# A change to a kernel

A Trainium2 kernel in raw Bass. Each change is traced through the code before it is run; then its result is given, and at the end why.

## The inputs

From the reference program:

~~~python
kernel_name = 'mk_gnn_resnorm_d4_gnn_r8_03eb74'
~~~

The reference program's inputs, by name, type and shape:

~~~text
x: float32 [1250, 1024]
src: int32 [21250]
dst: int32 [21250]
edge_type_8: int32 [21250]
L0_gnn_W: float32 [1024, 1024]
L0_gnn_b: float32 [1024]
L1_gnn_W_self0: float32 [1024, 1024]
L1_gnn_W_neigh0: float32 [1024, 1024]
L1_gnn_b0: float32 [1024]
L1_gnn_W_self1: float32 [1024, 1024]
L1_gnn_W_neigh1: float32 [1024, 1024]
L1_gnn_b1: float32 [1024]
L2_gnn_rms_w: float32 [1024]
L2_gnn_W_down: float32 [1024, 256]
L2_gnn_Wl: float32 [256, 256]
L2_gnn_Wr: float32 [256, 256]
L2_gnn_att: float32 [4, 64]
L2_gnn_W_up: float32 [256, 1024]
L3_gnn_weight: float32 [8, 1024, 1024]
L3_gnn_root: float32 [1024, 1024]
L3_gnn_bias: float32 [1024]
L3_gnn_w_gate: float32 [2048, 1024]
L3_gnn_b_gate: float32 [1024]
~~~

## The kernel

This version passes the check below. Parts that the changes do not touch are left out, as marked.

~~~python
from contextlib import ExitStack
import concourse.bass as bass
from concourse import mybir
F32 = mybir.dt.float32
F32R = mybir.dt.float32r
F16 = mybir.dt.float16
I32 = mybir.dt.int32
U16 = mybir.dt.uint16
ALU = mybir.AluOpType
ACT = mybir.ActivationFunctionType
AX = mybir.AxisListType
N = 1250
D = 1024
NT = 10
EP = 128
ET = 167
E_LAST = 41
NREL = 8
ROWS = [128] * 9 + [98]
CH = [(0, 418), (418, 416), (834, 416)]
TPAD = 1280
LN_EPS = 1e-5
RMS_EPS = 1e-6
NEG = -3.0e38
XS = 1024.0
WHOLE = 1.5 * 2.0 ** 23
KB = 1024
# ... lines 28 to 34 stand in the diff
YS = 56.0
BH = 2 * NBR
NS, NU = 16, 4
NSLAB = 12
X_LOADS = [("x", 7), *(("w", k) for k in range(8)), *(("x", p) for p in range(6, -1, -1))]
HS = 1024 * YS
NMX = 48
FOLD = [range(4 * n - 4, 4 * n) if 0 < n < 3 else range(8 + 104 * (n - 3) // 14, 8 + 104 * (n - 2) // 14) if 2 < n < 17 else range(0)
        for n in range(20)]
ONE_HOT = [range(0, E_LAST), range(E_LAST, 85), range(85, 129), range(129, ET)]
TALL = [NT] * BH
def behind(t):
    return min(max(int((t - 6) / (4.3 * NB)), 0), LAST_B)
SPLIT_SLAB = [behind(0 if q < NS else 52.5 * (q // 8 - 1) + 5.3 * (q % 8 // 2 + 1) + 3) for q in range(16 * NBR)]
COUNTED = [range(t, min(t + 14, ET)) for t in range(0, ET, 14)]
GROUPS, GT = 51, 4
TILES = GROUPS * GT
NPAD = TILES * 128
FAR = 1 << 20
SOON = 112
NGB, NUB, NYB, NOH, NZX, NLW = 6, 5, 3, 4, 3, 4
LATE_SET = (0, 0, 0, 0, 1, 0)
BESIDE_BUILD = {3: 0, 4: 1, 5: 2, 6: 3}
# ... lines 58 to 66 left out
class Signal:
    counted = False
    def __init__(self, h, step=1):
        self.h, self.step, self.n, self.at, self.total = h, step, 0, {}, 0
    def tick(self, *key):
        self.n += self.step
        self.at[key] = self.n
        return self.h, self.step
    def __call__(self, *key):
        return self.h, self.at[key] if Signal.counted else self.at.get(key, 0)
    def now(self):
        return self.h, self.n
class Banks:
# ... lines 80 to 90 left out
    def empty(self, *key):
        return self.out[self.former[key]] if Signal.counted else self.out[None]
    def at(self, *key):
        return self.tiles[self.of.get(key, 0)]
    def taken_out(self, signal, *key):
        h, step = signal.tick("bank", *key)
        self.out[key] = signal.now()
        return h, step
# ... lines 99 to 101 left out
    def wait_ge(self, h, v):
        if v > self.seen.get(h, 0):
            self.seen[h] = v
            self.e.wait_ge(h, v)
# ... lines 106 to 113 left out
def dedupe_groups(t0, n):
    return [list(range(g, min(g + 4, t0 + n))) for g in range(t0, t0 + n, 4)]
SPANS = [(0, 6), (6, 17), *((t0, min(t0 + 17, ET)) for t0 in range(17, ET, 17))]
SPAN_OF = [span for span in SPANS for t in range(*span)]
DUP0 = [[(ts, slice(t0, t1) if ts[-1] == t1 - 1 else None) for ts in dedupe_groups(t0, t1 - t0)] for t0, t1 in SPANS]
SPANS_FIRST = len(SPANS) - 3
def program(nc, x, xt, src, dst, ety, w0, b0, ws0, wn0, bb0, ws1, wn1, bb1, rmsw, wdown, wl, wr, att, wup, wupt,
            wslab, wroot, bias, wgx, wgu, bgate, out):
    ctx = ExitStack()
    with ctx:
        def at(name, shape, dt, kb):
            return nc.alloc_sbuf_tensor_at(name, shape, dt, offset=BASE + int(kb * KB))
        def dram(name, shape, dt=F32):
            return nc.dram_tensor(name, shape, dt, kind="Internal").ap()
        T0 = [dram(f"T0_{i}", (TPAD, N), U16) for i in range(3)]
# ... lines 129 to 135 left out
        EM = dram("EM", (TPAD, N * 4))
# ... lines 137 to 146 left out
        def steps(name):
            s = Signal(ctx.enter_context(nc.semaphore(name)))
            signals.append(s)
            return s
        def landed(name):
            s = Signal(ctx.enter_context(nc.semaphore(name)), 16)
            signals.append(s)
            return s
        P, V, A, G = steps("tensor_done"), steps("vector_done"), steps("scalar_done"), steps("gpsimd_done")
        edges, types, t0_fill0, b_in = landed("edges"), landed("types"), landed("t0_fill0"), landed("b_in")
        paced = [landed(f"paced{i}") for i in range(2)]
# ... lines 158 to 161 left out
        oh_in, rows_y = [landed(f"oh_in{i}") for i in range(NOH)], [landed(f"rows_y{i}") for i in range(NGB)]
        slab_in, bd_out = [landed(f"slab_in{i}") for i in range(NSLAB // 3)], landed("bd_out")
        x_in, x1_out = [landed(f"x_in{i}") for i in range(NX)], [landed(f"x1_out{i}") for i in range(NX)]
        w_in, t_out = [landed(f"w_in{i}") for i in range(2)], [landed(f"t_out{i}") for i in range(5)]
        t_in, h_in = [landed(f"t_in{i}") for i in range(5)], [landed(f"h_in{i}") for i in range(NL)]
        z_in, x2_out = [landed(f"z_in{i}") for i in range(NZ)], [landed(f"x2_out{i}") for i in range(NZ)]
        rf_in, vf_out = [landed(f"rf_in{i}") for i in range(6)], [landed(f"vf_out{i}") for i in range(3)]
        up_in = landed("up_in")
        ww_in = [[landed(f"ww_in{layer}{i}") for i in range(2)] for layer in range(2)]
        wd_in, wlr_in, xl_out, ed_out = landed("wd_in"), landed("wlr_in"), landed("xl_out"), landed("ed_out")
        slab_w, u_out = [landed(f"slab_w{i}") for i in range(6)], [landed(f"u_out{i}") for i in range(NU)]
        u_in, v_in = [landed(f"u_in{i}") for i in range(NUB)], [landed(f"v_in{i}") for i in range(2)]
        y_out, x3_out = [landed(f"y_out{i}") for i in range(NYB)], [landed(f"x3_out{i}") for i in range(2)]
        rows_in, em_put = [landed(f"rows_in{i}") for i in range(NG)], landed("em_put")
        dg_in = landed("dg_in")
        em_in = [landed(f"em_in{i}") for i in range(3)]
        wu_in, x2_in, bg_in = landed("wu_in"), landed("x2_in"), landed("bg_in")
        sx_in = landed("sx_in")
        late_in, zx_out = [landed(f"late_in{i}") for i in range(NLW)], [landed(f"zx_out{i}") for i in range(NZX)]
        xr_in = [landed(f"xr_in{i}") for i in range(3)]
        zx_in, out_put = [landed(f"zx_in{i}") for i in range(3)], [landed(f"out_put{i}") for i in range(3)]
        pairs = [ctx.enter_context(nc.psum_tensor(f"ps{i}", [128, 1024], F32)) for i in range(4)]
        psum = Banks([pairs[i // 2][:, 512 * (i % 2):512 * (i % 2) + 512] for i in range(8)], P.h)
# ... lines 185 to 191 stand in the diff
        times = at("times", [EP, ET], U16, 16.4375)
        adr = at("adr", [EP, 2, ET], I32, 10.375)
        cg = at("cg", [EP, ET], F32, 9)
        dg = at("dg", [128, NT], F32, 17.96875)
        ef = at("ef", [EP, 3, ET], F32, 11.75)
        key = at("key", [EP, 2, ET], F32, 13.75)
        dup = at("dup", [EP, 2, ET], F32, 15.125)
        tt = [at(f"tt{i}", [128, 256], F32, 11.75 + i) for i in range(5)]
        trash_i = at("trash_i", [128, 2], I32, 17.5)
        trash = at("trash", [128, 2], F32, 17.53125)
        onesf = at("onesf", [128, 2], F32, 17.59375)
        rw = at("rw", [128, 8], F32, 17.625)
        brel = at("brel", [128, 8], F32, 17.65625)
        bg = at("bg", [128, 8], F32, 17.6875)
        ident16 = at("ident16", [128, 128], F16, 17.71875)
        deg = at("deg", [128, 10], F32, 17.96875)
        dis = at("dis", [128, 10], F32, 18.03125)
        dinv = at("dinv", [128, 10], F32, 18.09375)
        rms = at("rms", [128, 10], F32, 18.15625)
        t10 = at("t10", [128, 10], F32, 18.21875)
        mvb = at("mvb", [128, NT, 2], F32, 18.28125)
        rsd = at("rsd", [128, NT], F32, 18.375)
# ... lines 214 to 231 left out
        slab = [at(f"slab{i}", [128, N], U16, O + 80 + 2.5 * i) for i in range(NSLAB)]
        step_i = at("step_i", [128, 64], I32, 1)
        step = at("step", [128, 64], F32, 1.25)
        own = at("own", [128, 4], F32, 2.84375)
# ... lines 236 to 257 left out
        dgp = at("dgp", [128, NT, 4], F32, O + 143.75)
# ... lines 259 to 335 left out
        which = [at(f"which{i}", [128, GT, 128], F16, 1 + i) for i in range(2)]
# ... lines 337 to 356 left out
        def tensor(pe):
# ... lines 358 to 367 left out
            def equal_keys(n, ts, room=5):
# ... lines 369 to 372 left out
                for m, t in enumerate(ts):
                    o = ps[0:EP, EP * m:EP * m + EP]
                    pe.matmul(o, ends16[:, 1, t:t + 1].broadcast_to([EP, EP]), nodes16[0:EP, 0:EP], start=True, stop=False)
                    i = pe.matmul(o, ends16[:, 0, t:t + 1].broadcast_to([EP, EP]), ident16[0:EP, 0:EP], start=False, stop=True)
                i.then_inc(*P.tick("eq", n, ts[0]))
            def degrees(c):
                if c == 0:
                    psum.take("degs", b=4)
                    w.wait_ge(*psum.empty("degs"))
                w.wait_ge(*V("oh", c))
                for m, t in enumerate(ONE_HOT[c]):
                    r = EP if c == 0 else EP - 1
                    i = pe.matmul(psum.at("degs")[0:32, 0:40], ohb[0:r, m, :], oha[0:r, m, :], start=(t == 0),
                                  stop=(t == ET - 1))
                i.then_inc(*P.tick("degs", c))
# ... lines 388 to 395 left out
            def project(n):
# ... lines 397 to 401 left out
                w.wait_ge(*paced[m % 2]("load", m))
                w.wait_ge(*paced[(m - 1) % 2]("load", m - 1))
# ... lines 404 to 411 left out
                        ps = psum.take("fold", g, m, b=5 + (2 * g + m) % 3)
                        w.wait_ge(*psum.empty("fold", g, m))
                    ps, t = psum.at("fold", g, m), sf[q % 6]
                    pe.matmul(ps[:, :], ups[:, 0, k, c], t[:, 0, :], start=(k == 0), stop=False)
                    pe.matmul(ps[:, :], ups[:, 0, k, c], t[:, 1, :], start=False, stop=False)
                    i = pe.matmul(ps[:, :], ups[:, 1, k, c], t[:, 0, :], start=False, stop=(k == 7))
                    if k == 7:
                        i.then_inc(*P.tick("fold", g, m))
                    elif m == 1:
                        i.then_inc(*P.tick("sf", q))
                if k == 7:
                    P.at["sf", q] = P.n
            for groups in DUP0[:SPANS_FIRST]:
                for ts, _ in groups:
                    equal_keys(0, ts)
            ps = psum.take("wmean", n=5)
            w.wait_ge(*up_in("up"))
            w.wait_ge(*psum.empty("wmean"))
            sum_of(ps[:, 0:256], [(onesf[:, 0:1].broadcast_to([128, 128]), upt[:, k, :]) for k in range(8)]).then_inc(*P.tick("wmean"))
            for n in range(20):
                project(n)
                if n < 3:
                    for ts, _ in DUP0[SPANS_FIRST + n]:
# ... lines 435 to 443 stand in the diff
                    pe.matmul(ps[:, 0:40], spread[:, :], dct[:, :], start=True, stop=True).then_inc(*P.tick("dega"))
                for q in FOLD[n]:
                    fold(q)
            def turn_rows(stage, i, tile):
                r = ROWS[i]
                for h in range(2):
                    ps = psum.take(stage, i, h)
                    w.wait_ge(*psum.empty(stage, i, h))
                    turn(ps, [(ps[:, 128 * m:128 * m + r], tile[0:r, 512 * h + 128 * m:512 * h + 128 * m + 128],
                               ident[0:r, 0:r]) for m in range(4)]).then_inc(*P.tick(stage, i, h))
            def first_layer(i, j, k):
                r = ROWS[i]
                ps = psum.at("z", i, j)
                for q, y in enumerate((yhi, ylo)):
                    ins = pe.matmul(ps[0:r, :], bp[0:ROWS[k], k, 128 * i:128 * i + r],
                                    y[0:ROWS[k], k, 512 * j:512 * j + 512], start=(k == 0 and q == 0),
                                    stop=(k == NT - 1 and q == 1))
                if k == NT - 1:
                    ins.then_inc(*P.tick("z", i, j))
            for i in range(4):
                for j in range(2):
                    psum.take("z", i, j)
            for k in range(NT):
# ... lines 467 to 478 left out
            def spread_weights(layer):
# ... lines 480 to 482 left out
                pe.matmul(ps[:, 0:2], wl_[0:2, layer, 2:3].broadcast_to([2, 128]), ident[0:2, 0:2], start=True, stop=True).then_inc(
# ... lines 484 to 519 left out
            for layer in range(2):
                for q in range(4):
# ... lines 522 to 540 left out
                    if layer == 0 and q == 1:
# ... lines 542 to 544 left out
                        pe.matmul(ps[:, 0:NBR], smx[0:NBR, NREL:].broadcast_to([NBR, 128]), ident[0:NBR, 0:NBR], start=True,
                                  stop=True).then_inc(*P.tick("bsc"))
                    if layer == 0 and q == 1:
# ... lines 548 to 551 left out
                        pe.matmul(ps[:, 16:16 + NT], onesf[:, 0:1].broadcast_to([128, 128]), rtot[:, :], start=True,
# ... lines 553 to 562 left out
                    if layer == 1 and q == 2:
# ... lines 564 to 566 left out
                        pe.matmul(ps[:, 0:1], wdm[0:1, 1:2].broadcast_to([1, 128]), ident[0:1, 0:1], start=True,
# ... lines 568 to 710 left out
            pe.matmul(ps[:, 0:3], smx[0:3, NREL:].broadcast_to([3, 128]), ident[0:3, 0:3], start=True,
# ... lines 712 to 768 left out
        def rsqrt(dve, w, y, v, t, *key):
            w.wait_ge(*A("sqrt", *key))
            dve.reciprocal(y, y).then_inc(*V.tick())
            w.wait_ge(*V.now())
            dve.tensor_tensor(t, v, y, ALU.mult).then_inc(*V.tick())
            w.wait_ge(*V.now())
            dve.tensor_tensor(t, t, y, ALU.mult).then_inc(*V.tick())
            w.wait_ge(*V.now())
            dve.tensor_scalar(out=t, in0=t, scalar1=-0.5, scalar2=1.5, op0=ALU.mult, op1=ALU.add).then_inc(*V.tick())
            w.wait_ge(*V.now())
            dve.tensor_tensor(y, y, t, ALU.mult).then_inc(*V.tick("rsqrt", *key))
        def rstd(dve, w, stage, i0, i1):
# ... lines 781 to 783 left out
            rsqrt(dve, w, rsd[:, i0:i1], vpe[:, i0:i1], nmr[:, i0:i1], stage, i0)
# ... lines 785 to 790 left out
        def vector(dve):
# ... lines 792 to 839 left out
            def low_fold(q):
# ... lines 841 to 843 left out
                dve.tensor_reduce(out=wmx[:, q:q + 1], in_=rf[q % 6][:, :], axis=AX.X, op=ALU.max,
# ... lines 845 to 867 left out
            def cell_hot(c):
                t0, n = COUNTED[c][0], len(COUNTED[c])
                if c == 0:
                    w.wait_ge(*t0_fill0("t0"))
                    w.wait_ge(*paced[0]("t0", 1))
                    w.wait_ge(*paced[1]("t0", 2))
# ... lines 874 to 877 left out
                for to, v, width in ((cell_a, key, 128), (cell_b, cnt, 80)):
                    dve.tensor_tensor(to[:, 0:n, :], v[:, 1, t0:t0 + n, None].broadcast_to([EP, n, width]),
                                      wide[:, None, 0:width].broadcast_to([EP, n, width]), ALU.is_equal).then_inc(
# ... lines 881 to 887 left out
            def sources():
                dve.tensor_reduce(out=own[:, :], in_=ident[:, :].rearrange("p (m b) -> p m b", m=4), axis=AX.X,
                                  op=ALU.add).then_inc(*V.tick())
                dve.tensor_copy(spread[:, :].rearrange("p (m b) -> p m b", m=4),
                                ident[0:32, None, 0:32].broadcast_to([32, 4, 32])).then_inc(*V.tick())
# ... lines 893 to 899 left out
                w.wait_ge(*V.now())
                dve.tensor_scalar(out=sab[:, 1, :], in0=sab[:, 1, :], scalar1=WHOLE, scalar2=None, op0=ALU.subtract).then_inc(
                    *V.tick())
                w.wait_ge(*V.now())
                dve.scalar_tensor_tensor(out=sab[:, 0, :], in0=sab[:, 1, :], scalar=-32.0, in1=sab[:, 0, :], op0=ALU.mult,
                                         op1=ALU.add).then_inc(*V.tick())
            def one_hot(c):
                t0, n = ONE_HOT[c][0], len(ONE_HOT[c])
                if c > 0:
                    w.wait_ge(*P("degs", c - 1))
                w.wait_ge(*V.now())
                for to, m, width in ((oha, 1, 40), (ohb, 0, 32)):
                    dve.tensor_tensor(to[:, 0:n, :], sab[:, m, t0:t0 + n, None].broadcast_to([EP, n, width]),
                                      step[:, None, 0:width].broadcast_to([EP, n, width]), ALU.is_equal).then_inc(
                        *V.tick("oh", c))
            def largest_piece(layer, j):
                w.wait_ge(*ww_in[layer][j % 2](j))
                dve.tensor_reduce(out=wm[layer][:, j:j + 1], in_=ww_[layer][j % 2][:, :, :], axis=AX.XY, op=ALU.max,
                                  apply_absolute_value=True).then_inc(*V.tick("wm", layer, j))
            def largest_of(layer):
                w.wait_ge(*V.now())
                dve.tensor_reduce(out=wl_[:, layer, 0:2], in_=wm[layer][:, :].rearrange("p (n j) -> p n j", n=2), axis=AX.X,
                                  op=ALU.max).then_inc(*V.tick("wl", layer))
# ... lines 923 to 929 stand in the diff
            w.wait_ge(*P("wmean"))
            dve.tensor_scalar(out=wmean[:, :], in0=psum.at("wmean")[:, 0:256], scalar1=1.0 / D, scalar2=None,
                              op0=ALU.mult).then_inc(*psum.taken_out(V, "wmean"))
            w.wait_ge(*V.now())
            dve.tensor_tensor(upt[:, :, :], upt[:, :, :], wmean[:, None, :].broadcast_to([128, 8, 256]),
                              ALU.subtract).then_inc(*V.tick("upt"))
            cells()
            def low_y(i):
                r = ROWS[i]
                for j in range(2):
                    c = slice(512 * j, 512 * j + 512)
                    w.wait_ge(*A("yhi", i, j))
                    dve.scalar_tensor_tensor(out=ylo[0:r, i, c], in0=yraw[0:r, i, c], scalar=dis[0:r, i:i + 1],
                                             in1=yhi[0:r, i, c].bitcast(F32), op0=ALU.mult,
                                             op1=ALU.subtract).then_inc(*V.tick("y", i, j))
            def add_slabs(k):
                r, s0, s1 = ROWS[k], slab[3 * k % NSLAB], slab[(3 * k + 1) % NSLAB]
                w.wait_ge(*slab_in[k % (NSLAB // 3)](k))
                dve.tensor_tensor(s0[0:r, :], s0[0:r, :], s1[0:r, :], ALU.add).then_inc(*V.tick("slab1", k))
            def whole_slab(k):
                r, s0, s2 = ROWS[k], slab[3 * k % NSLAB], slab[(3 * k + 2) % NSLAB]
                w.wait_ge(*V("slab1", k))
                if k == 1:
                    w.wait_ge(*P("fold", 2 * NFR - 1, 1))
                if k == 4:
                    for f in vf_out:
                        w.wait_ge(*f("last"))
                if k == 8:
                    w.wait_ge(*ct_out("ct"))
                dve.scalar_tensor_tensor(out=bp[0:r, k, :], in0=s0[0:r, :], scalar=1.0, in1=s2[0:r, :], op0=ALU.mult,
                                         op1=ALU.add, accum_out=dinv[0:r, k:k + 1]).then_inc(*V.tick("slab02", k))
                w.wait_ge(*V.now())
                blk = bp[0:r, k, 128 * k:128 * k + r]
                dve.tensor_tensor(blk, blk.bitcast(F32), ident[0:r, 0:r], ALU.add).then_inc(*V.tick("bp", k))
            for n in range(20):
                if n == 1:
                    w.wait_ge(*A("ups"))
                    dve.tensor_tensor(ups[:, 1, :, :], upt[:, :, :], ups[:, 0, :, :].bitcast(F32), ALU.subtract).then_inc(
                        *V.tick("ups"))
                for q in FOLD[n]:
                    low_fold(q)
                if n == 17:
                    w.wait_ge(*V.now())
                    dve.tensor_reduce(out=smx[:, 0:NBR], in_=wmx[:, :].rearrange("p (r q) -> p r q", r=NBR), axis=AX.X,
                                      op=ALU.max).then_inc(*V.tick("wmx"))
                    w.wait_ge(*V.now())
                    largest_of(0)
# ... lines 977 to 982 stand in the diff
                    for ts, columns in DUP0[SPANS_FIRST + n]:
                        equal_keys(0, ts, columns)
                if 2 <= n < 10:
                    for j in (2 * n - 4, 2 * n - 3):
                        largest_piece(0, j)
                if 2 <= n < 14:
                    cell_hot(n - 2)
                if n == 15:
# ... lines 991 to 1010 stand in the diff
                    add_slabs(k)
                    whole_slab(k)
                low_y(k)
            w.wait_ge(*V("bp", 9))
            dve.tensor_scalar(out=dinv[:, 0:9], in0=dinv[:, 0:9], scalar1=1.0, scalar2=None, op0=ALU.max).then_inc(*V.tick())
            dve.tensor_scalar(out=dinv[0:98, 9:10], in0=dinv[0:98, 9:10], scalar1=1.0, scalar2=None,
                              op0=ALU.max).then_inc(*V.tick())
            w.wait_ge(*V.now())
            dve.reciprocal(dinv[:, 0:9], dinv[:, 0:9]).then_inc(*V.tick())
            dve.reciprocal(dinv[0:98, 9:10], dinv[0:98, 9:10]).then_inc(*V.tick("dinv"))
            def turned_rows(stage, i):
                r = ROWS[i]
                for h in range(2):
                    pv = four(psum.at(stage, i, h), r)
                    s = (slice(None), slice(4 * h, 4 * h + 4), slice(128 * i, 128 * i + r))
                    w.wait_ge(*A(stage, i, h))
                    t = psum.taken_out(V, stage, i, h)
                    V.at[stage, i] = V.n
                    if stage in ("x2T", "x3T"):
                        to = (x16 if stage == "x2T" else x3t)
                        f, c = slice(4 * h, 4 * h + 4), slice(128 * i, 128 * i + r)
                        dve.scalar_tensor_tensor(out=to[:, f, 1, c], in0=pv, scalar=XS, in1=to[:, f, 0, c], op0=ALU.mult,
# ... lines 1033 to 1036 left out
            def largest_over_rows(layer):
                w.wait_ge(*P("wl", layer))
                dve.tensor_reduce(out=wl_[0:2, layer, 2:3], in_=psum.at("wl", layer)[0:2, 0:128], axis=AX.X, op=ALU.max).then_inc(
# ... lines 1040 to 1073 left out
            for i in range(NT):
                r, a = ROWS[i], i % NX
                w.wait_ge(*x_in[a](i))
                for j in range(2):
                    c = slice(512 * j, 512 * j + 512)
                    w.wait_ge(*P("z", i, j))
                    dve.scalar_tensor_tensor(out=zt[a][0:r, c], in0=psum.at("z", i, j)[0:r, :], scalar=dis[0:r, i:i + 1],
# ... lines 1081 to 1140 left out
            def edge_places(q, i):
# ... lines 1142 to 1160 left out
                elif (q, i) == (0, 3):
                    dve.tensor_tensor(member[:, :, :], e_bkt[:, None, :].broadcast_to([EP, NT, ET]),
                                      step[:, 0:NT, None].broadcast_to([EP, NT, ET]), ALU.is_equal).then_inc(*V.tick())
# ... lines 1164 to 1197 left out
                elif (q, i) == (1, 1):
                    w.wait_ge(*V.now())
                    dve.tensor_tensor(rank[:, :, :], rank[:, :, :], offs[:, :, None].broadcast_to([EP, NT, ET]), ALU.add).then_inc(
# ... lines 1201 to 1204 left out
                elif (q, i) == (1, 3):
                    w.wait_ge(*V.now())
                    dve.tensor_reduce(out=e_pos[:, :], in_=rank[:, :, :].rearrange("p i t -> p t i"), axis=AX.X, op=ALU.add).then_inc(
# ... lines 1208 to 1217 left out
                elif (q, i) == (1, 5):
                    dve.tensor_tensor(past[:, :, :], step[0:1, 0:GROUPS, None].broadcast_to([1, GROUPS, NT]),
                                      gend[0:1, None, :].broadcast_to([1, GROUPS, NT]), ALU.is_ge).then_inc(*V.tick())
                    w.wait_ge(*V.now())
                    dve.tensor_reduce(out=tile_f[:, :], in_=past[:, :, :], axis=AX.X, op=ALU.add).then_inc(*V.tick())
# ... lines 1223 to 1260 left out
            for layer in range(2):
# ... lines 1262 to 1266 left out
                for q in range(4):
# ... lines 1268 to 1284 left out
                    if layer == 0 and q == 0:
                        w.wait_ge(*P("bmx"))
                        dve.tensor_reduce(out=smx[0:NBR, NREL:], in_=psum.at("bmx")[0:NBR, 0:128], axis=AX.X, op=ALU.max).then_inc(
# ... lines 1288 to 1302 left out
                    for i in range(NT):
                        if layer == 0:
# ... lines 1305 to 1310 left out
                            if (q, i) == (1, 9):
                                w.wait_ge(*b_in("bb0"))
                                dve.tensor_reduce(out=wl_[:, 0, 3:4], in_=bc[:, :], axis=AX.X, op=ALU.max,
                                                  apply_absolute_value=True).then_inc(*V.tick())
                        else:
                            finish_outer(q, i)
                            if (q, i) == (0, 0):
                                w.wait_ge(*wd_in("wd"))
                                dve.tensor_tensor(wd[:, :, :], wd[:, :, :], rw[:, :, None].broadcast_to([128, 8, 256]),
                                                  ALU.mult).then_inc(*V.tick())
                            if (q, i) == (0, 2):
                                w.wait_ge(*V.now())
                                dve.tensor_reduce(out=wdm[:, 0:1], in_=wd[:, :, :], axis=AX.XY, op=ALU.max,
                                                  apply_absolute_value=True).then_inc(*V.tick("wdm"))
                            if (q, i) == (1, 0):
                                w.wait_ge(*P("wdm"))
                                dve.tensor_reduce(out=wdm[0:1, 1:2], in_=psum.at("wdm")[0:1, 0:128], axis=AX.X, op=ALU.max).then_inc(
# ... lines 1328 to 1348 left out
            dve.tensor_tensor(t10[:, :], rsd[:, :], rsd[:, :], ALU.mult).then_inc(*V.tick())
            w.wait_ge(*V.now())
            dve.tensor_tensor(t10[:, :], t10[:, :], mvb[:, :, 1], ALU.mult).then_inc(*V.tick())
            w.wait_ge(*V.now())
            dve.tensor_scalar(out=vpe[:, :], in0=t10[:, :], scalar1=RMS_EPS, scalar2=None, op0=ALU.add).then_inc(*V.tick("rmsv"))
            w.wait_ge(*V.now())
            w.wait_ge(*em_fill("em"))
            for i in range(NT):
                turned_rows("x2T", i)
                if i == 5:
                    rsqrt(dve, w, rms[:, :], vpe[:, :], t10[:, :], "rms")
# ... lines 1360 to 1388 left out
            for i0, i1 in ((0, 5), (5, 9), (9, 10)):
# ... lines 1390 to 1399 left out
                dve.tensor_tensor(zz_, zz_, atb[0:r, None, :].broadcast_to([r, m, 256]), ALU.mult).then_inc(*V.tick())
                w.wait_ge(*V.now())
                dve.tensor_reduce(out=ed[0:r, i0:i1, :].rearrange("p m h -> p (m h)"),
                                  in_=zz_.rearrange("p m (h d) -> p (m h) d", h=4), axis=AX.X, op=ALU.add).then_inc(*V.tick())
# ... lines 1404 to 1408 left out
                dve.tensor_tensor(ed[0:r, i0:i1, :], ed[0:r, i0:i1, :], dg[0:r, i0:i1, None].broadcast_to([r, m, 4]),
# ... lines 1410 to 1418 left out
            dve.tensor_reduce(out=yscale[:, 0:1], in_=sbw[:, 1, :], axis=AX.X, op=ALU.max).then_inc(*V.tick())
            def largest(j):
                w.wait_ge(*sx_in(j))
                dve.tensor_reduce(out=wmx2[:, j:j + 1], in_=sx[:, :], axis=AX.X, op=ALU.max,
# ... lines 1423 to 1426 left out
            for b, t0 in enumerate(range(0, ET, NB)):
                a, m = b % NG, min(NB, ET - t0)
                left, right, to = gl[a], gr[a], ee[:, t0:t0 + m, :].rearrange("p m h -> p (m h)")
# ... lines 1430 to 1440 left out
                dve.tensor_reduce(out=to, in_=left[:, 0:m, :].rearrange("p m (h d) -> p (m h) d", h=4), axis=AX.X,
# ... lines 1442 to 1444 left out
                dve.tensor_tensor(ee[:, t0:t0 + m, :], ee[:, t0:t0 + m, :], cg[:, t0:t0 + m, None].broadcast_to([EP, m, 4]),
# ... lines 1446 to 1452 left out
            dve.tensor_reduce(out=smx[:, 0:3], in_=wmx2[:, :].rearrange("p (r q) -> p r q", q=16), axis=AX.X,
                              op=ALU.max).then_inc(*V.tick("smx"))
            V.at["s8",] = V.n
            def maxima0(h):
                r = ROWS[0]
                w.wait_ge(*em_in[0](0))
                dve.tensor_reduce(out=mx[0:r, 0, h:h + 1], in_=eb[0][0:r, :, h], axis=AX.X, op=ALU.max,
                                  negate=True).then_inc(*V.tick("mx", 0, h))
            def maxima(i, part):
# ... lines 1462 to 1470 left out
                else:
# ... lines 1472 to 1478 left out
                    dve.tensor_reduce(out=mx[0:r, a, :], in_=m3[0:r, :, :].rearrange("p s h -> p h s"), axis=AX.X, op=ALU.max,
                                      negate=True).then_inc(*t)
            def normalise(i):
# ... lines 1482 to 1490 left out
                dve.tensor_tensor(gn[0:r, i, :].rearrange("p (h d) -> p h d", h=4), pv[:, :, 0:64],
                                  rd[0:r, a, :, None].broadcast_to([r, 4, 64]), ALU.mult).then_inc(*t)
# ... lines 1493 to 1551 left out
            dve.tensor_reduce(out=smx[0:3, NREL:], in_=psum.at("smx")[0:3, 0:128], axis=AX.X, op=ALU.max).then_inc(
# ... lines 1553 to 1681 left out
        def scalar(act):
# ... lines 1683 to 1705 left out
            act.dma_start(ei[EP - 1:EP, 1, 0:E_LAST], dst[whole:whole + E_LAST].rearrange("(p t) -> p t", p=1)).then_inc(
                *edges.tick())
            act.dma_start(ei[0:EP - 1, 2, :], ety[0:whole].rearrange("(p t) -> p t", t=ET)).then_inc(*types.tick())
            act.dma_start(ei[EP - 1:EP, 2, 0:E_LAST], ety[whole:whole + E_LAST].rearrange("(p t) -> p t", p=1)).then_inc(
                *types.tick("types"))
            w.wait_ge(*paced[0]("t0", 1))
            act.dma_start(upt[:, :, :], wupt).then_inc(*up_in.tick("up"))
            for q in range(5):
                load_fold(q)
            w.wait_ge(*V("upt"))
            copy(ups[:, 0, :, :], upt[:, :, :], "ups")
            for q in range(16 * NFR):
                if q >= 6:
                    w.wait_ge(*P("sf", q - 6))
                w.wait_ge(*rf_in[q % 6](q))
                copy(sf[q % 6][:, 0, :], rf[q % 6][:, :], "rf", q)
                if q + 5 < 16 * NFR:
                    load_fold(q + 5)
                if q % 8 == 3 and q > 8:
                    put_fold(q // 8 - 1)
            put_fold(2 * NFR - 1)
            for f in vf_out:
# ... lines 1728 to 1737 stand in the diff
                for h in range(2):
                    pv = four(psum.at(stage, i, h), r)
                    s = (slice(None), slice(4 * h, 4 * h + 4), slice(128 * i, 128 * i + r))
                    w.wait_ge(*P(stage, i, h))
                    if stage in ("x2T", "x3T"):
                        to = (x16 if stage == "x2T" else x3t)
                        act.mul(to[:, 4 * h:4 * h + 4, 0, 128 * i:128 * i + r], pv, XS).then_inc(*A.tick(stage, i, h))
                    elif split:
                        if stage == "hT":
                            w.wait_ge(*V("ssc", 1))
                        act.mul(xh16[s], pv, XS if stage == "xT" else ssc[:, 1, 2:3]).then_inc(*A.tick(stage, i, h))
                    else:
                        act.activation(xT[s], pv, ACT.Copy).then_inc(*psum.taken_out(A, stage, i, h))
                A.at[stage, i] = A.n
            for i in range(NT):
                r, a = ROWS[i], i % NX
                root_of(rsd[:, i:i + 1], vpe[:, i:i + 1], V("vpe", "rs1", i), "rs1", i)
                w.wait_ge(*V("rs1", i))
                act.activation(zt[a][0:r, :], zt[a][0:r, :], ACT.Identity, scale=rsd[0:r, i:i + 1],
                               bias=nmr[0:r, i:i + 1]).then_inc(*A.tick("x1", i))
                w.wait_ge(*A("x1", i))
                act.dma_start(X1[128 * i:128 * i + r, :], zt[a][0:r, :]).then_inc(*x1_out[a].tick(i))
# ... lines 1760 to 1803 left out
            def finish_inner(q, i):
                r, n = ROWS[i], NT * q + i
                a = n % 5
                w.wait_ge(*psum.out["so", 0, q, i] if Signal.counted else V.now())
# ... lines 1808 to 1827 left out
            def finish_outer(q, i):
                r, a = ROWS[i], (NT * q + i) % 5
                if q < 3:
                    w.wait_ge(*psum.out["so", 1, q, i] if Signal.counted else V.now())
# ... lines 1832 to 1914 left out
            for i in range(NT):
                r = ROWS[i]
                w.wait_ge(*psum.out["xlr", i] if Signal.counted else V.now())
# ... lines 1918 to 1954 left out
            for g in range(BH):
                for m in range(NT):
# ... lines 1957 to 1960 left out
                    if (g, m) == (BH - 1, 4):
                        act.activation(t10[:, 0:1], onesf[:, 0:1], ACT.Exp).then_inc(*A.tick())
# ... lines 1963 to 2126 left out
        def gpsimd(pool):
            w = Waits(pool)
            pool.memset(ei[:, :, :], 0).then_inc(*G.tick("ei"))
            pool.memset(zero_w[:, :], 0.0).then_inc(*G.tick("zero_w"))
# ... lines 2131 to 2133 left out
            pool.affine_select(out=ident[:, :], in_=ident[:, :], compare_op=ALU.not_equal, fill=1.0, base=0,
                               pattern=[[-1, 128]], channel_multiplier=1).then_inc(*G.tick())
            w.wait_ge(*G("lmask"))
            pool.affine_select(out=lmask[:, :], in_=lmask[:, :], compare_op=ALU.is_gt, fill=0.0, base=0,
                               pattern=[[-1, 128]], channel_multiplier=1).then_inc(*G.tick())
            pool.iota(step_i[:, :], pattern=[[1, 64]], base=0, channel_multiplier=0).then_inc(*G.tick())
            pool.iota(wide_i[:, :], pattern=[[1, 128]], base=0, channel_multiplier=0).then_inc(*G.tick())
            pool.iota(trash_i[:, 0:1], pattern=[[0, 1]], base=N * N, channel_multiplier=1).then_inc(*G.tick())
            pool.iota(trash_i[:, 1:2], pattern=[[0, 1]], base=NREL * N * N, channel_multiplier=1).then_inc(*G.tick())
            pool.memset(onesf[:, :], 1.0).then_inc(*G.tick("const"))
            def past_the_last(n, fill, key):
                w.wait_ge(*V(key))
                pool.affine_select(out=ef[:, n, :], in_=ef[:, n, :], compare_op=ALU.is_gt, fill=float(fill),
                                   base=ET * (EP - 1) + E_LAST, pattern=[[-1, ET]], channel_multiplier=-ET).then_inc(
                    *G.tick(key))
            past_the_last(1, N, "ef")
            def add_counts(table, n, t, bound):
                flat = table.rearrange("a b -> (a b)").rearrange("(c d) -> c d", d=1)
                return pool.indirect_dma_start(
                    out=flat, out_offset=bass.IndirectOffsetOnAxis(ap=adr[:, n, t:t + 1], axis=0),
                    in_=times[:, t:t + 1], in_offset=None, bounds_check=bound, oob_is_err=True, compute_op=ALU.add)
            for t, n in enumerate(ORDER):
                if n == 0:
                    w.wait_ge(*t0_fill0("t0"))
                else:
                    w.wait_ge(*paced[n - 1]("t0", n))
# ... lines 2160 to 2166 stand in the diff
            def share(t):
                if t >= 2:
                    w.wait_ge(*ct_in[t % 2](t - 2))
                pool.indirect_dma_start(
                    out=cnt[:, 1, t:t + 1], out_offset=None, in_=CT.rearrange("a b -> (a b)").rearrange("(c d) -> c d", d=1),
                    in_offset=bass.IndirectOffsetOnAxis(ap=adr[:, 1, t:t + 1], axis=0)).then_inc(*ct_in[t % 2].tick(t))
            def put_record(t):
                if t >= 2:
                    w.wait_ge(*pt_put[t % 2](t - 2))
                to, of = (place[:, t:t + 1], rec_i[:, t, :]) if t < SOON else (rest_i[:, t - SOON, 4:5], rest_i[:, t - SOON, 0:4])
                pool.indirect_dma_start(
                    out=PT, out_offset=bass.IndirectOffsetOnAxis(ap=to, axis=0), in_=of,
                    in_offset=None, bounds_check=NPAD - 1, oob_is_err=True).then_inc(*pt_put[t % 2].tick(t))
            def multiplicity(t):
                w.wait_ge(*bd_out("bd"))
                if t >= 2:
                    w.wait_ge(*cg_in[t % 2](t - 2))
                pool.indirect_dma_start(
                    out=cg[:, t:t + 1], out_offset=None, in_=BD.rearrange("a b -> (a b)").rearrange("(c d) -> c d", d=1),
                    in_offset=bass.IndirectOffsetOnAxis(ap=adr[:, 0, t:t + 1], axis=0)).then_inc(*cg_in[t % 2].tick(t))
            w.wait_ge(*ct_out("ct"))
            w.wait_ge(*V("cells"))
            for t in range(ET):
# ... lines 2190 to 2200 left out
            def put_logits(t):
# ... lines 2202 to 2204 left out
                pool.indirect_dma_start(
                    out=diag, out_offset=bass.IndirectOffsetOnAxis(ap=adr[:, 0, t:t + 1], axis=0),
                    in_=ee[:, t, :], in_offset=None, bounds_check=TPAD * N - 1, oob_is_err=True).then_inc(*em_put.tick("last"))
            w.wait_ge(*xl_out("last"))
            for t in range(ET):
# ... lines 2210 to 2212 left out
                for to, table, row in ((gl, XL, 0), (gr, XR, 1)):
                    pool.indirect_dma_start(
                        out=to[a][:, m, :], out_offset=None, in_=table,
                        in_offset=bass.IndirectOffsetOnAxis(ap=ei[:, row, t:t + 1], axis=0)).then_inc(
# ... lines 2217 to 2261 left out
            for t in range(TILES):
# ... lines 2263 to 2265 left out
                pool.indirect_dma_start(
                    out=yg[a][:, :], out_offset=None, in_=YD, in_offset=bass.IndirectOffsetOnAxis(ap=recs_i[:, t, 0:1], axis=0),
                    bounds_check=NREL * N - 1, oob_is_err=False).then_inc(*rows_y[a].tick(t))
            for i in range(NT):
                r = ROWS[i]
                w.wait_ge(*zx_in[i % 3](i))
                w.wait_ge(*bg_in("bgate"))
                pool.tensor_tensor(zr[i % 3][0:r, :], zr[i % 3][0:r, :], bgr[0:r, :], ALU.add).then_inc(*G.tick("zx", i))
                w.wait_ge(*A("tanh", i))
                w.wait_ge(*xr_in[i % 3](i))
                pool.tensor_tensor(th[i % 2][0:r, :], th[i % 2][0:r, :], xr[i % 3][0:r, :], ALU.subtract).then_inc(*G.tick("th", i))
        def sync(sp):
            w = Waits(sp)
            def fill(table, value, r0, r1):
                u = value.shape[1]
                n = (r1 - r0) // 128 * (table.shape[1] // u)
                return sp.dma_start(table[r0:r1, :].rearrange("(p a) (b f) -> p (a b) f", p=128, f=u),
                                    value[:, None, :].broadcast_to([128, n, u]), allow_slow_non_contiguous=False)
            def bias_rows(v):
                return sp.dma_start(bc[:, :], v.rearrange("(a n) -> a n", a=1).broadcast_to([128, D]))
            w.wait_ge(*G("ei"))
            whole = ET * (EP - 1)
            sp.dma_start(ei[0:EP - 1, 0, :], src[0:whole].rearrange("(p t) -> p t", t=ET)).then_inc(*edges.tick())
# ... lines 2289 to 2298 stand in the diff
                w.wait_ge(*s.now())
                to, of = (wt[:, k, :], w0[:, k, :]) if a == "w" else (xin[:, N * k:N * k + N], xt[:, N * k:N * k + N])
                sp.dma_start(to, of).then_inc(*s.tick("load", m))
                if (a, k) == ("w", 7):
                    bias_rows(b0).then_inc(*b_in.tick("b0"))
            def load_piece_of(layer, j):
                if j < 16:
                    if j < 2 and layer == 0:
                        w.wait_ge(*V("ups"))
                    elif j < 2:
                        w.wait_ge(*P("am", 9, 2))
                    else:
                        w.wait_ge(*V("wm", layer, j - 2))
                    sp.dma_start(ww_[layer][j % 2][:, :, :], sage_weights[layer][j // 8][j % 8]).then_inc(
                        *ww_in[layer][j % 2].tick(j))
            for j in range(16):
                load_piece_of(0, j)
            w.wait_ge(*V("shares"))
            sp.dma_start(CT, shares[:, :]).then_inc(*ct_out.tick("ct"))
            def load_x(i):
                sp.dma_start(zt[i % NX][0:ROWS[i], :], x[128 * i:128 * i + ROWS[i], :]).then_inc(*x_in[i % NX].tick(i))
            def load_next_x(i):
# ... lines 2321 to 2323 left out
            for u in range(30):
# ... lines 2325 to 2330 left out
                sp.dma_start(slab[u % NSLAB][0:ROWS[k], :], T0[n][128 * k:128 * k + ROWS[k], :]).then_inc(*slab_in[k % (NSLAB // 3)].tick(k))
# ... lines 2332 to 2343 left out
            def load_loops():
                w.wait_ge(*V("rsqrt", "dis"))
# ... lines 2346 to 2425 left out
            w.wait_ge(*psum.out["so", 0, 3, 9] if Signal.counted else V.now())
# ... lines 2427 to 2444 left out
            sp.dma_start(atb[:, :], att.rearrange("h d -> (h d)").rearrange("(a n) -> a n", a=1).broadcast_to(
# ... lines 2446 to 2508 left out
            sp.dma_start(bgr[:, :], bgate.rearrange("(a n) -> a n", a=1).broadcast_to([128, D])).then_inc(*bg_in.tick("bgate"))
# ... lines 2510 to 2591 left out
        def count_steps():
            Signal.counted = False
# ... lines 2594 to 2597 left out
            Signal.counted = True
# ... lines 2599 to 2620 left out
def kernel(**inputs):
# ... lines 2622 to 2626 left out
    for name in _INS:
# ... lines 2628 to 2630 left out
        if name == "x_t":
            a = np.concatenate([a[:, :, i:i + 128].reshape(128, -1) for i in range(0, N, 128)][::-1], axis=1)
# ... lines 2633 to 2648 left out
~~~

## The check

Each version is built for the chip and then run in the instruction-level simulator with its race detector on. The run must end, and the outputs must be finite and agree with the reference within bounds. A version can fail by a data race, a semaphore race, a deadlock, NaN or inf, wrong values, a read of memory that it has not written, or a refusal by the build. The simulator fills memory that was never written with NaN and refuses most reads of bytes that still belong to an earlier tile. The race detector takes semaphore waits and drains, with what follows from them, as order. Queue order serves between TensorE's matmuls and transposes, except in the row-tile case below; on another engine it does not order a compute instruction's write after an earlier compute instruction's read, whatever the distance. It also counts as data races, when nothing orders them, two engines on one PSUM bank and 32-partition quadrant, reads included; two matmuls from different row tiles of one tiling mode into one bank and quadrant; and two Pool instructions in which different Q7 cores both read or both write the same 16 partitions, the cores being counted from each operand's start partition. A wait on an engine's compute instruction covers its earlier compute instructions. Most reads of SBUF or PSUM bytes last written under another tensor's name are refused, padding included.

## Change 1, to the kernel above

~~~diff
--- before.py
+++ after.py
@@ -28,7 +28,7 @@
 BASE = 16512
 NX, NL, NZ, NB, NPT, LAG = 4, 4, 10, 3, 11, 5
 NG, LAST_B = 3, (ET - 1) // NB
-ORDER = ([0, 1, 0, 1] + [2, 1, 0] * ET)[:ET]
+ORDER = ([0, 0, 1, 0, 1] + [2, 1, 0] * ET)[:ET]
 TURN_D = (8, 9, 2, 3, 4, 5, 6, 7, 0, 1)
 NBR = 7
 NFR = NBR
@@ -185,7 +185,7 @@
         ident = at("ident", [128, 128], F32, 0)
         lmask = at("lmask", [128, 128], F32, 0.5)
         zero_w = at("zero_w", [128, N], F32, 200.46875)
-        zero_c = zero_w[:, 0:N // 2].bitcast(U16)
+        zero_c = zero_w[:, :].bitcast(U16)
         bc = at("bc", [128, D], F32, 3)
         ei = at("ei", [EP, 3, ET], I32, 7)
         cnt = at("cnt", [EP, 2, ET], F32, 9)
@@ -435,9 +435,9 @@
                         equal_keys(0, ts)
                 if 3 <= n < 15:
                     counts(n - 3)
-                if 15 <= n < 19:
-                    degrees(n - 15)
-                if n == 19:
+                if 14 <= n < 18:
+                    degrees(n - 14)
+                if n == 18:
                     ps = psum.take("dega", b=4)
                     w.wait_ge(*V("dct"))
                     w.wait_ge(*psum.empty("dega"))
@@ -923,7 +923,7 @@
             for n, groups in enumerate(DUP0[:SPANS_FIRST]):
                 for ts, columns in groups:
                     equal_keys(0, ts, columns)
-                if n == 1:
+                if n == 3:
                     w.wait_ge(*types("types"))
                     dve.tensor_copy(ef[:, 2, :], ei[:, 2, :]).then_inc(*V.tick("types"))
             dve.memset(mvb[:, :, :], 1.0).then_inc(*V.tick())
@@ -977,6 +977,7 @@
                 if n == 18:
                     add_slabs(0)
                 if n == 19:
+                    rsqrt(dve, w, dis[:, :], deg[:, :], t10[:, :], "dis")
                     whole_slab(0)
                 project(n)
                 if n < 3:
@@ -991,20 +992,22 @@
                     one_over_counts()
                 if n == 10:
                     sources()
-                if 14 <= n < 18:
-                    one_hot(n - 14)
-                if n == 18:
+                if 13 <= n < 17:
+                    one_hot(n - 13)
+                if n == 17:
                     w.wait_ge(*P("degs", 3))
                     dve.tensor_copy(dct[:, :], psum.at("degs")[0:32, 0:40]).then_inc(*psum.taken_out(V, "degs"))
                     V.at["dct",] = V.n
-            w.wait_ge(*P("dega"))
-            dve.tensor_tensor(dgp[:, :, :], psum.at("dega")[:, 0:40].rearrange("p (i m) -> p i m", m=4),
-                              own[:, None, :].broadcast_to([128, NT, 4]), ALU.mult).then_inc(*psum.taken_out(V, "dega"))
-            w.wait_ge(*V.now())
-            dve.tensor_reduce(out=deg[:, :], in_=dgp[:, :, :], axis=AX.X, op=ALU.add).then_inc(*V.tick())
-            w.wait_ge(*V.now())
-            dve.tensor_scalar(out=deg[:, :], in0=deg[:, :], scalar1=1.0, scalar2=None, op0=ALU.add).then_inc(*V.tick("deg"))
-            rsqrt(dve, w, dis[:, :], deg[:, :], t10[:, :], "dis")
+                if n == 18:
+                    w.wait_ge(*P("dega"))
+                    dve.tensor_tensor(dgp[:, :, :], psum.at("dega")[:, 0:40].rearrange("p (i m) -> p i m", m=4),
+                                      own[:, None, :].broadcast_to([128, NT, 4]), ALU.mult).then_inc(
+                        *psum.taken_out(V, "dega"))
+                    w.wait_ge(*V.now())
+                    dve.tensor_reduce(out=deg[:, :], in_=dgp[:, :, :], axis=AX.X, op=ALU.add).then_inc(*V.tick())
+                    w.wait_ge(*V.now())
+                    dve.tensor_scalar(out=deg[:, :], in0=deg[:, :], scalar1=1.0, scalar2=None, op0=ALU.add).then_inc(
+                        *V.tick("deg"))
             w.wait_ge(*V("rsqrt", "dis"))
             for k in range(NT):
                 if k > 0:
@@ -1728,10 +1731,12 @@
                 f.at["last",] = f.n
             root_of(dis[:, :], deg[:, :], V("deg"), "dis")
             w.wait_ge(*V("rsqrt", "dis"))
+            w.wait_ge(*P("y", 19))
             for i in range(NT):
                 r = ROWS[i]
                 for j in range(2):
                     c = slice(512 * j, 512 * j + 512)
+                    w.wait_ge(*psum.out["y", 2 * i + j] if Signal.counted else V.now())
                     act.mul(yhi[0:r, i, c], yraw[0:r, i, c], dis[0:r, i:i + 1]).then_inc(*A.tick("yhi", i, j))
             def turned_rows(stage, i, split):
                 r = ROWS[i]
@@ -2160,7 +2165,7 @@
                 w.wait_ge(*t0_add[n].now())
                 w.wait_ge(*V("adr", 0, SPAN_OF[t][1] - 1))
                 add_counts(T0[n], 0, t, TPAD * N - 1).then_inc(*t0_add[n].tick(t))
-                if t == 3:
+                if t == 6:
                     past_the_last(2, NREL, "types")
             for s in t0_add:
                 s.at["last",] = s.n
@@ -2289,10 +2294,10 @@
             sp.dma_start(ei[EP - 1:EP, 0, 0:E_LAST], src[whole:whole + E_LAST].rearrange("(p t) -> p t", p=1)).then_inc(
                 *edges.tick())
             w.wait_ge(*G("zero_w"))
-            fill(T0[0], zero_c, 0, TPAD).then_inc(*t0_fill0.tick("t0"))
+            fill(T0[0].rearrange("(a t) b -> a (t b)", t=2), zero_c, 0, TPAD // 2).then_inc(*t0_fill0.tick("t0"))
             w.wait_ge(edges.h, edges.total)
-            fill(T0[1], zero_c, 0, TPAD).then_inc(*paced[0].tick("t0", 1))
-            fill(T0[2], zero_c, 0, TPAD).then_inc(*paced[1].tick("t0", 2))
+            fill(T0[1].rearrange("(a t) b -> a (t b)", t=2), zero_c, 0, TPAD // 2).then_inc(*paced[0].tick("t0", 1))
+            fill(T0[2].rearrange("(a t) b -> a (t b)", t=2), zero_c, 0, TPAD // 2).then_inc(*paced[1].tick("t0", 2))
             sp.dma_start(BD[N:N + 1, :], zero_w[0:1, :]).then_inc(*bd_out.tick())
             for m, (a, k) in enumerate(X_LOADS):
                 s = paced[m % 2]
~~~

### Trace

1. Hunks in order.
   - `ORDER`: five leading entries `0,0,1,0,1`; it steers `T0`, `t0_add` and the Pool adds.
   - `zero_c`: all of `zero_w` as U16, 2500 wide instead of 1250.
   - Tensor loop: `degrees` moves from n=15..18 to n=14..17 and `dega` from 19 to 18 (PSUM bank 4).
   - Vector: the `types` copy moves from span 1 to span 3.
   - Vector n=19: `rsqrt` for `dis` is placed before `whole_slab(0)`.
   - Vector loop: `one_hot` moves to n=13..16, `dct` to 17, the `deg` computation to 18.
   - Scalar: adds waits on `P("y", 19)` and `psum.out["y", 2 * i + j]`.
   - Pool: `past_the_last(2, ...)` moves from t==3 to t==6.
   - Sync: the three `T0` fills use a paired-row view.

2. `ORDER`. t=0 adds into T0[0] after `t0_fill0`. t=1 is table 0 again and waits `t0_add[0].now()`, the full count of t=0. t=2 is table 1 and waits `paced[0]`. t=5 is the first table 2 and waits `paced[1]`. The slice stops at ET=167. Every add to one table follows the earlier add's completion, which the Trainium skill requires of accumulating DMAs. This closes.

3. Fills. The view has 640 rows of 2500. With u=2500, n = 640//128 * (2500//2500) = 5, so both sides are [128, 5, 2500]. 128*5*2500 = 1,600,000 = 1280*1250, so the whole table is covered. Is the wider source written? `pool.memset(zero_w[:, :], 0.0)` covers all 5000 bytes per partition, and `w.wait_ge(*G("zero_w"))` precedes the fills. A run of 5000 bytes is far from any descriptor limit. Later users of the upper half of `zero_w` are not all printed. Nothing printed breaks.

4. Types. SPANS are (0,6), (6,17), and nine more from 17, so 11 in all, and SPANS_FIRST is 8; n==3 exists. Pool at t=6 waits `V("types")`, ticked after Vector's span 3 (t up to 50). Could Vector wait on a Pool add beyond t=6 before that? Spans 0..3 wait on Tensor's `eq` groups and on edges; no printed wait there names `t0_add`. The single `past_the_last(2, NREL, "types")` still follows the copy. It closes on the printed lines.

5. The degree chain at its end. Vector n=16 makes `one_hot(3)`; Tensor n=17 runs `degrees(3)`; Vector n=17, after `project(17)`, waits `P("degs", 3)` and copies `dct`. Tensor n=18 waits `V("dct")` and issues `dega`; Vector n=18 waits for it and ticks `deg`. Scalar's `root_of(dis, deg, V("deg"))` follows the 112 fold copies, and FOLD ends at n=16 (8+104*14//14 = 112). Vector n=19 then waits `A("sqrt", "dis")`. No link here runs backwards.

6. Scalar's new waits. Formerly `rsqrt` followed `project(19)` on Vector; now it precedes it, so `yraw` for n=19 needs another order. `psum.out["y", 2 * i + j]` supplies it, with keys 0..19 for i=0..9, j=0..1. Could Vector's `project(19)` need Scalar's `yhi`? It comes after `rsqrt` and `whole_slab(0)`, and neither waits on `yhi`; `low_y` does so only after the loop. This closes.

7. The front of the degree chain, around n=14. Tensor n=14 runs `project(14)`, `counts(11)` (last, as 3 <= n < 15), then `degrees(0)`. `degrees(0)` does `psum.take("degs", b=4)` and `w.wait_ge(*psum.empty("degs"))`, so it waits until the former tile of bank 4 is taken out. Which tile is that?

8. The body of `counts` (388 to 395) is left out, so its bank must be inferred. It runs for twelve trips over `cell_a`/`cell_b`, 128 by 80 one-hots, and the result is read once, in `one_over_counts()`: the output is an accumulation held open from n=3 to n=14. `fold` rotates through banks 5, 6 and 7 (`b=5 + (2 * g + m) % 3`) from n=1 to n=16, so none of these is free. In the passing code `degs` sits in bank 4 while `project` runs for n=15..18, so the projection stays in 0..3. Bank 4 is the place left for `counts`, unless it takes a bank from the projection's rotation.

9. With `counts` in bank 4, who frees it? `one_over_counts()`, called on Vector under `if n == 15:`, after `project(15)`. Vector n=13: `cell_hot(11)`, then `one_hot(0)`, with no wait on Tensor for c=0. Vector n=14: `project(14)`, then `one_hot(1)`, whose `if c > 0: w.wait_ge(*P("degs", c - 1))` waits `P("degs", 0)`. That tick is issued by `degrees(0)` on Tensor at n=14, which waits for bank 4 to be emptied by Vector at n=15. Vector cannot reach n=15.

10. Was the cycle absent before? Before, `one_hot(0)` was at n=14, `degrees(0)` at n=15, and `one_hot(1)` at n=15 after `one_over_counts()` in program order. Tensor at n=15 had `project(15)` ahead of its wait for the bank, and Vector's stream had `project(15)`, then the take-out of the counts, and only then the wait on `P("degs", 0)`. The new placement moves both ends a trip earlier and leaves `one_over_counts()` at 15.

11. Could something else empty the bank? Scalar's printed stream at that stage copies folds and stores them; Pool and DMA cannot reach PSUM, as the Trainium skill's PSUM page says. Vector's lines between are printed: `cell_hot`, `one_over_counts` at 15, `sources` at 10, `one_hot`. No earlier take-out appears.

12. `one_hot(0)` a trip earlier: does it overwrite `cell_a`/`cell_b`? Addresses are left out. At n=13 nothing printed orders it after `counts(11)` on Tensor, so an overlap would be a race. `dgp` is written at n=18 before the last projection; its neighbours at O+143.75 are left out and give no finding.

13. Weighing. The fills, the table order, the types move and the new Scalar waits close. The finding is a cycle: Vector `one_hot(1)` at n=14 waits for `degrees(0)`, which waits for bank 4, freed by Vector at n=15. It holds on every schedule if `counts` holds bank 4, which the bank use around it points to but no printed line states. The forecast is a deadlock; if `counts` lies in another bank, the version would likely pass.

Verdict before the run: it deadlocks (chance of passing: 36 in 100).

### Result

The version passed the check. It also gave the right result on a Trainium2 chip.

## Why change 1 passed

A near version failed with a data race:

~~~text
RaceCondition: Single-core race (core 0)
READ(yraw_108) without proper synchronization with prior op WRITE(yraw_108) which is DVE instruction #559, but this READ is only synchronized with DVE instructions through #556.
Prior Instruction I-19930 : DVE TensorTensor wait:S[tensor_done]>=213 out=[dt.float32@yraw_108_set+9728:[[10240, 98], [1, 512]]] in=[dt.float32@ps0_set:[[1024, 98], [1, 512]], dt.float32@bc_52_set+512:[[1024, 98], [1, 512]]] op=AluOpType.add  update:S[vector_done]++1
[cut]
~~~

From that version to this one:

~~~diff
--- before.py
+++ after.py
@@ -1737,4 +1737,5 @@
                 for j in range(2):
                     c = slice(512 * j, 512 * j + 512)
+                    w.wait_ge(*psum.out["y", 2 * i + j] if Signal.counted else V.now())
                     act.mul(yhi[0:r, i, c], yraw[0:r, i, c], dis[0:r, i:i + 1]).then_inc(*A.tick("yhi", i, j))
             def turned_rows(stage, i, split):
~~~

The place most likely to break is Scalar's read of `yraw`. Before the change, Vector ran `rsqrt` for `dis` after the loop. Scalar's `w.wait_ge(*V("rsqrt", "dis"))` therefore covered every `yraw` write, because a wait on an engine's compute instruction covers its earlier compute instructions (the check's stated rule). Now `rsqrt` runs at n == 19 before `whole_slab(0)` and `project(n)`, so the last write comes after that tick.

The near version lacked only `w.wait_ge(*psum.out["y", 2 * i + j] if Signal.counted else V.now())`. Its message names a write by DVE #559 at `yraw_108_set+9728`. Since 9728 = 9*1024 + 512, this is i=9, j=1, key 19. The reader was ordered only through #556. The gap of three likely counts `slab02`, `bp` and then the `y` add, with #556 the last `rsqrt` step.

`w.wait_ge(*P("y", 19))` cannot help: it orders Scalar after Tensor's matmuls, not after Vector's add out of `ps0`. The added line waits for the tick at which that bank is taken out, and the message shows the add updating `vector_done`. No cycle arises on the printed lines: `project(19)` follows `rsqrt` and `whole_slab(0)`, and neither waits on `yhi`. `low_y`, which does, comes after the loop.

The trace in hindsight. Step 8 went wrong: "Bank 4 is the place left for `counts`". It rested on four things that no printed line states: that `counts` holds one accumulation open, that the projection never leaves banks 0 to 3, that it uses all four of them, and that `counts` takes no bank from the projection's rotation, an exception the step named and then set aside. Step 9 built its cycle on that bank. The links it read are right: `one_hot(1)` at n=14 does wait `P("degs", 0)`, and `one_over_counts()` does stand at n == 15. The claim that `degrees(0)` must wait for that take-out has no printed line behind it, and the pass refutes it. So the end of step 9, "Vector cannot reach n=15", is false, and the forecast of step 13 falls with it.

The printed code showed a `take` at `b=4` and the fold's 5, 6 and 7, but no `take` for `counts`. That was a reason to leave the cycle as an open question and rest the verdict on what closed.

Step 6 reached the real risk and closed it with the right line, though it did not say that `P("y", 19)` alone would be too weak. Its place in the weighing was too small. The counts in steps 2 to 4 hold.

To carry over. When a tick that other engines wait on is moved earlier in its engine's stream, list the writes that now come after it, and check that each reader is ordered after the write itself, by the writing engine's own tick or by what follows from a wait on it, not only after the producer that feeds the write.
